# A change to a kernel

A Trainium2 kernel in raw Bass for eight cores. Each change is traced through the code before it is run; then its result is given, and at the end why.

## The inputs

From the reference program:

~~~python
kernel_name = 'mk_adaln_attn_ffn_d1_seqx_r4_9bdb05'
~~~

The reference program's inputs, by name, type and shape, before any split over the cores:

~~~text
x: float32 [4, 512, 512]
cond_2048: float32 [4, 512]
L0_cond_W_ih: float32 [512, 1536]
L0_cond_W_hh: float32 [512, 1536]
L0_cond_b_ih: float32 [1536]
L0_cond_b_hh: float32 [1536]
L0_attn_w_q_a: float32 [512, 384]
L0_attn_q_a_ln: float32 [384]
L0_attn_w_q_b: float32 [384, 3072]
L0_attn_w_kv_a: float32 [512, 192]
L0_attn_kv_a_ln: float32 [128]
L0_attn_w_kv_b: float32 [128, 4096]
L0_attn_w_out: float32 [2048, 512]
L0_cond2_rms_weight: float32 [512]
L0_cond2_Wk: float32 [512, 512]
L0_cond2_Wo: float32 [512, 512]
L0_cond2_ln_gamma: float32 [512]
L0_cond2_ln_beta: float32 [512]
L0_ffn_W_up: float32 [2048, 512]
L0_ffn_W_gate: float32 [2048, 512]
L0_ffn_W_down: float32 [512, 2048]
~~~

## The kernel

This version passes the check below. Parts that the changes do not touch are left out, as marked.

~~~python
from contextlib import ExitStack
import concourse.bass as bass
import numpy as np
from concourse import mybir
F32 = mybir.dt.float32
F16 = mybir.dt.float16
BF16 = mybir.dt.bfloat16
ACT = mybir.ActivationFunctionType
ALU = mybir.AluOpType
AX_X = mybir.AxisListType.X
NCORES = 8
P = 128
B, T, D = 4, 512, 512
HALVES = NCORES // B
C = D // P
NT = T // P
NH = 16
QL, KL = 384, 128
DN, DR, DV = 128, 64, 128
QC = QL // P
F = 2048
FT = F // P
TO = T // HALVES
NO = TO // P
NBLK, BLK = 8, T // 8
QSCALE = float(1.0 / np.sqrt(DN + DR))
RMS_EPS = 1e-6
TERN_EPS = 1e-8
UP = 64.0
PRODUCTS = ((0, 0), (0, 1), (1, 0))
LOW = 4096.0
RZ = 2 * D
TW = 512
NPIECE = 3 * C * F // TW
HALF_P = P // 2
WIDTHS = (P, HALF_P)
TILES = [(0, P)] + [(start, HALF_P) for start in range(P, T, HALF_P)]
UNITS = [(q, tuple(range(h, h + P // width))) for q, (_, width) in enumerate(TILES) for h in range(0, NH, P // width)]
NU = len(UNITS)
FIRST = [next(g for g, unit in enumerate(UNITS) if unit[0] == q) for q in range(len(TILES))]
FIRST_UNIT = 14
PACE = {P: 3, HALF_P: 6, "last": 5}
PHASES = {P: dict(project_rope=0, project=1, copy_q=1, rotate=1, scores_latent=3, scores_rope=3, row_max=3, exponent=4,
                  normalise=4, turn_probs=6, copy_probs=6, values=8, copy_o=8, output=11),
          HALF_P: dict(project_rope=1, project=2, copy_q=2, rotate=1, scores_latent=4, scores_rope=5, row_max=5,
                       exponent=6, normalise=6, turn_probs=8, copy_probs=8, values=12, copy_o=12, output=15),
          "last": dict(project_rope=0, project=2, copy_q=2, rotate=1, scores_latent=4, scores_rope=5, row_max=5,
                       exponent=6, normalise=6, turn_probs=8, copy_probs=8, values=11, copy_o=11, output=13)}
AT_END = {P: {2: dict(output=14), 1: dict(values=11, copy_o=11, output=14)},
          HALF_P: {2: dict(output=14), 1: dict(values=14, copy_o=14, output=17)}, "last": {}}
WARM = 4
WARM_LATENTS = (8, 4, 14, 6)
WARM_DRAIN = (2, 4, 8)
WARM_MIX = (4, 24, 8, 6)
TERN_AFTER = (22, 38, NPIECE)
def flat(x):
    return x.rearrange("p a b -> p (a b)")
def rope_leads(g):
    return len(UNITS[g][1]) > 1 or UNITS[g][1][0] % 2 == 0
def ropes_until(g):
    return sum(rope_leads(i) for i in range(g + 1))
def background():
    parts = {}
    at = 0
    for g, (q, _) in enumerate(UNITS[:FIRST[-1]]):
        pace = "last" if q == len(TILES) - 2 else TILES[q][1]
        if g == FIRST[q]:
            at = max(at, sum(TILES[q]) + FIRST_UNIT)
        phases = {**PHASES[pace], **AT_END[pace].get(FIRST[q + 1] - g, {})}
        for name, phase in phases.items():
            parts.setdefault(at + phase, []).append((name, g))
        if g + 1 in FIRST:
            parts.setdefault(at + phases["output"], []).append(("add_attention", g))
            parts.setdefault(at + phases["output"] + 1, []).append(("sum_blocks", g))
        at += PACE[pace]
    return parts
def key_chunks(q):
    end = sum(TILES[q])
    return [(k, min(P, end - k * P)) for k in range((end + P - 1) // P)]
def build(nc, a):
    tern_scratch = nc.dram_tensor("tern_scratch", [3, P, C * F], F16, kind="Internal").ap()
    with ExitStack() as ctx:
        def sem(name):
            return ctx.enter_context(nc.semaphore(name))
        def sb(stack, name, shape, dt=F32):
            return stack.enter_context(nc.sbuf_tensor(name, shape, dt))
        bank = [ctx.enter_context(nc.psum_tensor(f"bank{i}", [P, 512], F32)) for i in range(8)]
# ... lines 88 to 106 left out
def recurrence_and_attention(nc, a, tern_scratch, sem, sb, bank, ident, ones, minus_half, x1_t, block_parts, w_scale, late,
# ... lines 108 to 133 left out
    hist = sb("hist", [P, C, T])
    bias_rows = flat(hist[:])[0:1, 0:2 * RZ].rearrange("p (i n) -> p i n", i=2)
    fold_in = sb("fold_in", [P, 2, QL + KL + DV + D])
    fold_flat = flat(fold_in[:])
    prob, prob_t = (fold_flat[:, i * 2 * T:(i + 1) * 2 * T].rearrange("p (s n) -> p s n", s=2) for i in range(2))
    w_rope_in = sb("w_rope_in", [P, 2, QC * P])
    mix_in = flat(w_rope_in[:])[:, 0:D]
    block_t = sb("block_t", [P, C, NBLK])
    w_rope = sb("w_rope", [P, NH // 2, 2, QC * P], F16)
    raw = sb("raw", [P, 2, TW])
    abs_part = sb("abs_part", [P, 3, NPIECE // 3])
    abs_sum = sb("abs_sum", [P, 3])
    limits = sb("limits", [P, 2, 3])
    below = sb("below", [P, TW])
    tern_piece = sb("tern_piece", [P, TW], F16)
    kv_t, k_rot = x_t[:, 0], x_t[:, 1]
    kv_rows = x_t[:, 2].rearrange("p (k n) -> p k n", k=NT)
    lat_raw = x_t[:, 3].rearrange("p (m n) -> p m n", m=QC + 1)
    w_qa = sb("w_qa", [P, C, QL])
    w_kva = sb("w_kva", [P, C, 2 * P])
    rope = sb("rope", [P, T])
    rope_q = sb("rope_q", [P, 2, T])
    dup = sb("dup", [P, P])
    ident_bf = sb("ident_bf", [P, P], BF16)
    causal = sb("causal", [P, sum(WIDTHS)], BF16)
    ln_q = sb("ln_q", [P, QC])
    ln_kv = sb("ln_kv", [P, 1])
    lat_sq = sb("lat_sq", [P, QC + 1, P])
    def rz_full(tile, s):
        return below[:] if tile == 0 and s == 1 else flat(lat_sq[:])
    rms = sb("rms", [P, 2])
    rms_diag = sb("rms_diag", [P, 2, P])
    k_turned = sb("k_turned", [P, P])
    q_lat = sb("q_lat", [P, QC, P])
    q_parts = rz_bias[:, 0:QL].bitcast(F16).rearrange("p (s m n) -> p s m n", s=2, m=QC)
    o_parts = rz_bias[:, QL:QL + 2 * P].bitcast(F16).rearrange("p (v s n) -> p v s n", v=2, s=2)
    q_t = sb("q_t", [P, 2, P])
    q_rot = sb("q_rot", [P, 2, P])
    negmax = sb("negmax", [P, 2])
    row_sum = sb("row_sum", [P, 2])
    row_inv = sb("row_inv", [P, 2])
    rz_bank, n_bank, y_bank, q_bank, s_bank, turn_bank, rope_bank, o_bank = bank
# ... lines 176 to 181 left out
    ld_raw = [sem("ld_raw0"), sem("ld_raw1")]
# ... lines 183 to 195 left out
    abs_total, abs_mm, limit_step = sem("abs_total"), sem("abs_mm"), sem("limit_step")
    below_done, tern_done = sem("below_done"), sem("tern_done")
    tern_stored = sem("tern_stored")
# ... lines 199 to 206 left out
    ms_done, rms_done, krot_done, lat_done = sem("ms_done"), sem("rms_done"), sem("krot_done"), sem("lat_done")
    diag_done, rms_mm = sem("diag_done"), sem("rms_mm")
    kvr_mm, kvr_done = sem("kvr_mm"), sem("kvr_done")
    rope_mm, rot_done, proj_mm, q_copied = sem("rope_mm"), sem("rot_done"), sem("proj_mm"), sem("q_copied")
    s_mm, max_done, exp_done, inv_done, norm_done = (sem("s_mm"), sem("max_done"), sem("exp_done"), sem("inv_done"),
                                                     sem("norm_done"))
    tr_mm, pt_done, pv_mm, o_done, y_mm, x1_done = (sem("tr_mm"), sem("pt_done"), sem("pv_mm"), sem("o_done"),
                                                    sem("y_mm"), sem("x1_done"))
    RZ_STEP = [None] + [5 + 8 * (i - 1) for i in range(1, 2 * NT)]
    N_STEP = [None] + [RZ_STEP[-1] + 8 + C * (i - 1) for i in range(1, NT)]
    FOLD_STEP = N_STEP[-1] + C
    FOLD_PACE = 3
    ABS_STEP = 20
    MIX_STEP, MIX_PACE = FOLD_STEP + FOLD_PACE * NH + 12, 3
    LATENTS = 14
    LIMIT_STEP = ABS_STEP + 2 * NPIECE + 2
    START = {start + width: q for q, (start, width) in enumerate(TILES[:-1])}
    def latent_at(t):
        for r in range(1, LATENTS):
            if t - r in START:
                return START[t - r], r
        return None, None
    parts_at = background()
    n_terms = n_bank[:, 0:6 * C].rearrange("p (m s) -> p m s", s=6)
    N_CONST = 7
    N_ATT = 10
    with nc.Block() as block:
        @block.sync
        def _(sp):
            sp.dma_start(x_t[:, :, 0:P], a["x_t"][:, :, 0:P]).then_inc(ld_x[0], 16)
            def load_whh(c):
                sp.dma_start(w_raw[:, c], a["w_hh"][:, c]).then_inc(ld_whh[c], 16)
            def load_wih(c):
                sp.dma_start(w_ih[:, c], a["w_ih"][:, c]).then_inc(ld_wih[c], 16)
            load_whh(0)
            load_wih(0)
            for i, name in enumerate(("rz_bias", "rz_bias2")):
                sp.dma_start(bias_rows[:, i], a[name]).then_inc(ld_const, 16)
            for dst, src in ((ident, "ident"), (onehot, "onehot"), (n_bias, "n_bias"), (h0, "h0"), (hn_bias, "hn_bias")):
# ... lines 246 to 266 left out
            for name, dst in small.items():
                sp.dma_start(dst[:], a[name]).then_inc(ld_small, 16)
            sp.wait_ge(rope_out, NH // 2)
            for i in range(2 * C):
                if i > 0:
                    sp.wait_ge(mix_out, i)
                sp.dma_start(mix_in, a[("wk_t", "wo_t")[i // C]][:, i % C]).then_inc(ld_mix, 16)
            sp.wait_ge(tern_stored, 16 * NPIECE)
            sp.wait_ge(r_and_s, 2 * T)
            sp.wait_ge(n_put, T)
            for w in range(3):
                sp.dma_start(tern[w], tern_scratch[w]).then_inc(ld_tern[w], 16)
        @block.tensor
        def _(pe):
            def gi_rz(tile, s, c):
                if c == 0 and tile > 0:
                    pe.wait_ge(gi_full, 2 * tile + s - 1)
                for half in range(2):
                    mm = pe.matmul((q_bank, y_bank)[s][half * HALF_P:half * HALF_P + HALF_P, :],
                                   x_t[:, c, tile * HALF_P:tile * HALF_P + HALF_P],
                                   w_ih[:, c, s * 512:s * 512 + 512], start=(c == 0), stop=(c == C - 1),
                                   skip_group_check=True)
                if c == C - 1:
                    mm.then_inc(gi_rz_mm, 1)
            def gi_n(tile, m):
                if tile * C + m >= 2:
                    pe.wait_ge(gi_n_done, tile * C + m - 1)
                for c in range(C):
                    mm = pe.matmul((rope_bank, s_bank)[m % 2][:, 0:P], w_ih[:, c, RZ + m * P:RZ + m * P + P],
                                   x_t[:, c, tile * P:tile * P + P], start=(c == 0), stop=(c == C - 1))
                mm.then_inc(gi_n_mm, 1)
            def fold_qk(head):
                pe.wait_ge(ld_fold[head % 2], head // 2 * 16 + 16)
                if head == 0:
                    pe.wait_ge(gi_full, 4 * NT)
                else:
                    pe.wait_ge(qk_out, head)
                for m in range(QC):
                    mm = pe.matmul(q_bank[:, m * P:m * P + P], fold_in[:, head % 2, m * P:m * P + P],
                                   fold_in[:, head % 2, QL:QL + KL], start=True, stop=True)
                mm.then_inc(qk_mm, 1)
            def fold_vo(head, half):
                if half == 0 and head == 0:
                    pe.wait_ge(gi_n_done, C * NT)
                elif half == 0:
                    pe.wait_ge(vo_out, head)
                cols = slice(half * D // 2, half * D // 2 + D // 2)
                mm = pe.matmul(rope_bank[:, cols], fold_in[:, head % 2, QL + KL:QL + KL + DV],
                               fold_in[:, head % 2, QL + KL + DV:][:, cols], start=True, stop=True)
                if half == 1:
                    mm.then_inc(vo_mm, 1)
            def gate_inputs(t):
                if t > 0:
                    pe.wait_ge(turned, 3 * t)
                if t % HALF_P == 0:
                    pe.wait_ge(gi_rz_done, 2 * (t // HALF_P) + 2)
                for j in range(4):
                    pe.matmul(rz_bank[32 * j:32 * j + 2, 0:2 * P], onehot[:, t % HALF_P, :],
                              rz_in[:, t // HALF_P, j * 2 * P:j * 2 * P + 2 * P], start=True, stop=False,
                              skip_group_check=True)
# ... lines 327 to 351 left out
            def latent_q(q, m):
                start, width = TILES[q]
                if m == 0:
                    pe.wait_ge(h_kept, start + width)
                    if q == 0:
                        pe.wait_ge(qk_out, NH)
                        pe.wait_ge(vo_out, NH)
                        pe.wait_ge(ld_att, 16 * N_ATT)
                    else:
# ... lines 361 to 366 left out
            def latent_kv(q, i):
                start, width = TILES[q]
                if i == 0 and q > 0:
                    pe.wait_ge(rot_done, FIRST[q])
                for c in range(C):
                    mm = pe.matmul(rope_bank[:, i * P:i * P + width], w_kva[:, c, i * P:i * P + P],
                                   hist[:, c, start:start + width], start=(c == 0), stop=(c == C - 1))
                if i == 1:
                    mm.then_inc(lat_mm, 1)
            def square_sums(q):
                width = TILES[q][1]
                pe.wait_ge(sq_done, 2 * q + 2)
                if q > 0:
                    pe.wait_ge(o_done, FIRST[q])
                else:
                    pe.wait_ge(limit_step, 1)
                for m in range(QC):
                    pe.matmul(o_bank[0:width, 0:1], lat_sq[:, m, 0:width], ones[:, 0:1], start=(m == 0),
                              stop=(m == QC - 1))
                pe.matmul(o_bank[0:width, 1:2], lat_sq[:, QC, 0:width], ones[:, 0:1], start=True, stop=True
                          ).then_inc(ss_mm, 1)
            def spread_rms(q):
                width = TILES[q][1]
                pe.wait_ge(diag_done, 2 * q + 2)
                for i in range(2):
                    mm = pe.matmul(o_bank[:, i * P:i * P + width], ones[0:width, :], rms_diag[0:width, i, 0:width],
                                   start=True, stop=True)
                mm.then_inc(rms_mm, 1)
            def spread_keys(q):
                width = TILES[q][1]
                pe.wait_ge(raw_done, 3 * q + 3)
                pe.matmul(rope_bank[:, 2 * P:2 * P + width], dup[:], k_turned[:, 0:width], start=True, stop=True
                          ).then_inc(dup_mm, 1)
            def value_rows(q):
                start, width = TILES[q]
                pe.wait_ge(lat_done, 4 * q + 1)
                if q > 0:
                    pe.wait_ge(pt_done, FIRST[q])
                first, end = start // P * P, start + width
                pe.transpose(turn_bank[0:end - first, 0:P], kv_t[:, first:end], ident[:]).then_inc(kvr_mm, 1)
            def project_rope(g):
                q, heads = UNITS[g]
                width = TILES[q][1]
                if g == FIRST[q]:
                    pe.wait_ge(krot_done, q + 1)
                    pe.wait_ge(qlat_parts, q + 1)
                    if q == 0:
                        pe.wait_ge(rope_out, NH // 2)
                else:
                    pe.wait_ge(rot_done, g)
# ... lines 417 to 423 left out
            def project(g):
                q, heads = UNITS[g]
                width = TILES[q][1]
                if g > FIRST[q]:
                    pe.wait_ge(q_copied, g)
                for i, head in enumerate(heads):
                    for m in range(QC):
                        for n, (w, part) in enumerate(PRODUCTS):
                            mm = pe.matmul(q_bank[:, i * width:i * width + width], wqk[:, head, w, m * P:m * P + P],
                                           q_parts[:, part, m, 0:width], start=(m == 0 and n == 0),
                                           stop=(m == QC - 1 and n == 2))
                mm.then_inc(proj_mm, 1)
            def scores_latent(g):
                q, _ = UNITS[g]
                start, width = TILES[q]
                end = start + width
                pe.wait_ge(q_copied, g + 1)
                if g > 0:
                    pe.wait_ge(exp_done, g)
                pe.matmul(s_bank[:, 0:end], q_t[:, g % 2], kv_t[:, 0:end], start=True, stop=False,
                          skip_group_check=True)
            def scores_rope(g):
                q, _ = UNITS[g]
                start, width = TILES[q]
                end, mask = start + width, sum(w for w in WIDTHS if w > width)
                pe.wait_ge(rot_done, g + 1)
                pe.matmul(s_bank[:, start:end], ident_bf[:], causal[:, mask:mask + width], start=False, stop=False,
                          skip_group_check=True)
                pe.matmul(s_bank[:, 0:end], q_rot[:, g % 2], k_rot[:, 0:end], start=False, stop=True,
                          skip_group_check=True).then_inc(s_mm, 1)
            def turn_probs(g):
                q, _ = UNITS[g]
                pe.wait_ge(norm_done, g + 1)
                if g == FIRST[q]:
                    pe.wait_ge(kvr_done, q + 1)
                if g > 0:
                    pe.wait_ge(pt_done, g)
                for k, rows in key_chunks(q):
                    tr = pe.transpose(turn_bank[0:rows, k * P:k * P + P], prob[:, g % 2, k * P:k * P + rows], ident[:])
                tr.then_inc(tr_mm, 1)
            def values(g):
                q, _ = UNITS[g]
                pe.wait_ge(pt_done, g + 1)
                if g == FIRST[q]:
                    pe.wait_ge(lat_done, 4 * q + 4)
                else:
                    pe.wait_ge(o_done, g)
                chunks = key_chunks(q)
                for k, rows in chunks:
                    mm = pe.matmul(o_bank[:, 0:P], kv_rows[0:rows, k, :], prob_t[0:rows, g % 2, k * P:k * P + P],
                                   start=(k == 0), stop=(k == len(chunks) - 1))
                mm.then_inc(pv_mm, 1)
# ... lines 476 to 489 left out
            def stay_warm(out, moving, count):
                for _ in range(count):
                    pe.matmul(out, onehot[:, 0, 0:1], moving, start=False, stop=False, skip_group_check=True)
            def between(t):
# ... lines 494 to 505 left out
                if t == LIMIT_STEP + 1:
                    pe.wait_ge(abs_total, 1)
                    pe.matmul(o_bank[:, 0:3], ones[:], abs_sum[:], start=True, stop=True).then_inc(abs_mm, 1)
                q, r = latent_at(t)
                if r in (1, 2, 3):
# ... lines 511 to 571 left out
            def warm(count):
                stay_warm(rz_bank[0:1, 0:2 * P], wqk[:, 0, 0, 0:2 * P], count)
# ... lines 574 to 603 left out
        def _(act):
            def split_high(c):
                act.wait_ge(ld_whh[c], 16)
                act.activation(w_high[:, c], w_raw[:, c], ACT.Copy).then_inc(w_split[0], 1)
            def split_low(c):
                act.wait_ge(w_split[1], c + 1)
                act.activation(w_low[:, c], w_raw[:, c], ACT.Copy, scale=LOW).then_inc(w_split[2], 1)
            def gi_n(tile, m):
                act.wait_ge(gi_n_mm, tile * C + m + 1)
                banks = (rope_bank, s_bank, turn_bank, o_bank) if tile == 0 else (rope_bank, s_bank) * 2
                act.activation(n_in[:, tile * P:tile * P + P, m], banks[m][:, 0:P], ACT.Identity,
                               scale=2 * UP, bias=n_bias[:, m:m + 1]).then_inc(gi_n_done, 1)
            def gi_high_part(tile, s):
                act.wait_ge(gi_full, 2 * tile + s + 1)
                act.activation(rz_in[:, tile, s * 512:s * 512 + 512], rz_full(tile, s), ACT.Copy).then_inc(gi_high, 1)
            def step(t):
                act.wait_ge(r_pre, t + 1)
                act.activation(n_coef[:, :, 3], pre[:, 0], ACT.Tanh, scale=0.5 / UP).then_inc(r_and_s, 1)
                act.wait_ge(z_pre, t + 1)
                act.activation(h_coef[:, :, 2], pre[:, 1], ACT.Tanh, scale=-0.5 / UP).then_inc(z_gate, 1)
                act.wait_ge(n_pre, t + 1)
                act.activation(h_arg[:, :, 1:4:2], n_sum[:, :, 5].unsqueeze(2).to_broadcast([P, C, 2]), ACT.Tanh,
                               scale=0.5 / UP).then_inc(n_gate, 1)
                if (t + 1) % P == 0 and t + 1 < T:
                    act.wait_ge(gi_n_done, ((t + 1) // P) * C + C)
                if t + 1 < T:
                    put_n(t + 1)
            def put_n(t):
                act.activation(n_terms[:, :, 5], n_in[:, t], ACT.Copy).then_inc(n_put, 1)
            def abs_sums(i):
                act.wait_ge(ld_raw[i % 2], i // 2 * 16 + 16)
                act.activation(below[:], raw[:, i % 2], ACT.Abs,
                               accum_out=abs_part[:, i // (NPIECE // 3), i % (NPIECE // 3):i % (NPIECE // 3) + 1]
                               ).then_inc(abs_done, 1)
            def squares(q, i):
                width = TILES[q][1]
                act.wait_ge(raw_done, 3 * q + i + 1)
                if q > 0:
                    act.wait_ge(ss_mm, q)
                ms = slice(0, QC) if i == 0 else slice(QC, QC + 1)
                act.activation(lat_sq[:, ms, 0:width], lat_raw[:, ms, 0:width], ACT.Square).then_inc(sq_done, 1)
            def keep_keys(q):
                start, width = TILES[q]
                act.wait_ge(dup_mm, q + 1)
                act.activation(k_rot[:, start:start + width], rope_bank[:, 2 * P:2 * P + width], ACT.Copy
                               ).then_inc(krot_done, 1)
            def keep_value_rows(q):
                rows = key_chunks(q)[-1][1]
                act.wait_ge(kvr_mm, q + 1)
                if q > 0:
                    act.wait_ge(pv_mm, FIRST[q])
                act.activation(kv_rows[0:rows, TILES[q][0] // P, :], turn_bank[0:rows, 0:P], ACT.Copy
                               ).then_inc(kvr_done, 1)
            def copy_q(g):
                act.wait_ge(proj_mm, g + 1)
                if g >= 2:
                    act.wait_ge(s_mm, g - 1)
                act.activation(q_t[:, g % 2], q_bank[:, 0:P], ACT.Copy, scale=QSCALE / UP).then_inc(q_copied, 1)
            def exponent(g):
                end = sum(TILES[UNITS[g][0]])
                act.wait_ge(max_done, g + 1)
                if g >= 2:
                    act.wait_ge(tr_mm, g - 1)
                act.activation(prob[:, g % 2, 0:end], s_bank[:, 0:end], ACT.Exp, bias=negmax[:, g % 2:g % 2 + 1],
                               accum_out=row_sum[:, g % 2:g % 2 + 1]).then_inc(exp_done, 1)
            def query_high(q):
                width = TILES[q][1]
                act.wait_ge(lat_done, 4 * q + 4)
                act.activation(q_parts[:, 0, :, 0:width], q_lat[:, :, 0:width], ACT.Copy).then_inc(qlat_high, 1)
            def output_high(g):
                act.wait_ge(pv_mm, g + 1)
                if g >= 2:
                    act.wait_ge(y_mm, g - 1)
                act.activation(o_parts[:, g % 2, 0], o_bank[:, 0:P], ACT.Copy).then_inc(o_high, 1)
# ... lines 678 to 774 left out
        def _(dve):
            def split_rest(c):
                dve.wait_ge(w_split[0], c + 1)
                dve.tensor_tensor(w_raw[:, c], w_raw[:, c], w_high[:, c], ALU.subtract).then_inc(w_split[1], 1)
            def gi_rz(tile, s):
                dve.wait_ge(gi_rz_mm, 2 * tile + s + 1)
                if tile > 0:
                    dve.wait_ge(gi_rz_done, 2 * tile + s)
                dve.tensor_tensor(rz_full(tile, s), (q_bank, y_bank)[s][:], rz_bias[:, s * 512:s * 512 + 512], ALU.add
                                  ).then_inc(gi_full, 1)
            def gi_low_part(tile, s):
                dve.wait_ge(gi_high, 2 * tile + s + 1)
                low = rz_in[HALF_P:, tile, s * 512:s * 512 + 512]
                dve.tensor_tensor(low, rz_full(tile, s)[HALF_P:, :], low, ALU.subtract).then_inc(gi_rz_done, 1)
            def step(t):
                def gate(i, signal):
                    dve.wait_ge(turned, 3 * t + 1 + 2 * i)
                    dve.tensor_tensor(pre[:, i], turn[:, i, :, 0], turn[:, i, :, 1], ALU.add).then_inc(signal, 1)
                dve.wait_ge(rz_mm, t + 1)
                dve.wait_ge(h_put, t + 1)
                dve.transpose(flat(turn[:, 0]), rz_bank[:, 0:P]).then_inc(turned, 1)
                dve.transpose(flat(turn[:, 1, 0:C // 2]), rz_bank[:, P:P + HALF_P]).then_inc(turned, 1)
                gate(0, r_pre)
                dve.transpose(flat(turn[:, 1, C // 2:]), rz_bank[:, P + HALF_P:2 * P]).then_inc(turned, 1)
                gate(1, z_pre)
                dve.wait_ge(r_and_s, 2 * t + 2)
# ... lines 801 to 808 left out
                dve.wait_ge(h_done, 2 * t + 3)
                dve.tensor_tensor(h_parts[:, :, 4], h_full[:, :, 4], h_parts[:, :, 5], ALU.subtract).then_inc(h_low, 1)
                dve.tensor_scalar(h_arg[:, :, 0:3:2], h_full[:, :, 4].unsqueeze(2).to_broadcast([P, C, 2]), 1.0 / UP, None,
                                  ALU.mult).then_inc(h_put, 1)
                dve.tensor_scalar(hist[:, :, t], h_full[:, :, 4], 1.0 / UP, None, ALU.mult).then_inc(h_kept, 1)
            def keep_latents(q, i):
                start, width = TILES[q]
                dve.wait_ge(lat_mm, 2 * q + (0 if i == 0 else 1) + 1)
                if i == 0:
                    dve.tensor_copy(lat_raw[:, 0:QC, 0:width],
                                    q_bank[:, 0:QL].rearrange("p (m n) -> p m n", m=QC)[:, :, 0:width]
                                    ).then_inc(raw_done, 1)
                elif i == 1:
                    dve.tensor_copy(lat_raw[:, QC, 0:width], rope_bank[:, 0:width]).then_inc(raw_done, 1)
                else:
                    dve.tensor_tensor(k_turned[:, 0:width], rope_bank[:, P:P + width], rope[:, start:start + width],
                                      ALU.mult).then_inc(raw_done, 1)
            def mean_squares(q):
                rows = TILES[q][1]
                dve.wait_ge(ss_mm, q + 1)
                for i, width in enumerate((QL, KL)):
                    dve.tensor_scalar(rms[0:rows, i:i + 1], o_bank[0:rows, i:i + 1], 1.0 / width, RMS_EPS, ALU.mult,
                                      ALU.add).then_inc(ms_done, 1)
            def rms_on_diagonal(q):
                width = TILES[q][1]
                dve.wait_ge(rms_done, q + 1)
                for i in range(2):
                    dve.tensor_scalar(rms_diag[0:width, i, 0:width], ident[0:width, 0:width], rms[0:width, i:i + 1], None,
                                      ALU.mult).then_inc(diag_done, 1)
            def scale_latents(q):
                start, width = TILES[q]
                dve.wait_ge(rms_mm, q + 1)
                dve.scalar_tensor_tensor(kv_t[:, start:start + width], lat_raw[:, QC, 0:width], ln_kv[:, 0:1],
                                         o_bank[:, P:P + width], ALU.mult, ALU.mult).then_inc(lat_done, 1)
                for m in range(QC):
                    dve.scalar_tensor_tensor(q_lat[:, m, 0:width], lat_raw[:, m, 0:width], ln_q[:, m:m + 1],
                                             o_bank[:, 0:width], ALU.mult, ALU.mult).then_inc(lat_done, 1)
            def query_low(q):
                width = TILES[q][1]
                dve.wait_ge(qlat_high, q + 1)
                dve.tensor_tensor(q_parts[:, 1, :, 0:width], q_lat[:, :, 0:width], q_parts[:, 0, :, 0:width],
                                  ALU.subtract).then_inc(qlat_parts, 1)
            def rotate(g):
                q, heads = UNITS[g]
                start, width = TILES[q]
# ... lines 854 to 862 left out
                mul.then_inc(rot_done, 1)
            def row_max(g):
                end = sum(TILES[UNITS[g][0]])
                dve.wait_ge(s_mm, g + 1)
                dve.tensor_reduce(negmax[:, g % 2:g % 2 + 1], s_bank[:, 0:end], AX_X, ALU.max, negate=True
                                  ).then_inc(max_done, 1)
            def normalise(g):
                end = sum(TILES[UNITS[g][0]])
                dve.wait_ge(exp_done, g + 1)
                dve.reciprocal(row_inv[:, g % 2:g % 2 + 1], row_sum[:, g % 2:g % 2 + 1]).then_inc(inv_done, 1)
                dve.wait_ge(inv_done, g + 1)
                dve.tensor_scalar(prob[:, g % 2, 0:end], prob[:, g % 2, 0:end], row_inv[:, g % 2:g % 2 + 1], None,
                                  ALU.mult).then_inc(norm_done, 1)
            def copy_o(g):
                dve.wait_ge(o_high, g + 1)
                dve.tensor_tensor(o_parts[:, g % 2, 1], o_bank[:, 0:P], o_parts[:, g % 2, 0], ALU.subtract
                                  ).then_inc(o_done, 1)
            def add_attention(q):
                start, width = TILES[q]
                dve.wait_ge(y_mm, FIRST[q + 1] if q + 1 < len(TILES) else NU)
                dve.scalar_tensor_tensor(x1_t[:, :, start:start + width],
                                         y_bank[:, 0:C * width].rearrange("p (c n) -> p c n", c=C), 1.0 / UP,
                                         x1_t[:, :, start:start + width], ALU.mult, ALU.add).then_inc(x1_done, 1)
            def sum_blocks(q):
                start, width = TILES[q]
                dve.wait_ge(x1_done, q + 1)
                for n in range(NBLK):
                    if start < n * BLK + BLK <= start + width:
                        dve.tensor_reduce(block_t[:, :, n:n + 1], x1_t[:, :, n * BLK:n * BLK + BLK], AX_X, ALU.add
                                          ).then_inc(blocks_summed, 1)
            def between(t):
                for tile in range(1, 2 * NT):
                    for s in range(2):
                        if t == RZ_STEP[tile] + C * s + C - 1:
                            gi_rz(tile, s)
                        elif t == RZ_STEP[tile] + C * s + C:
                            gi_low_part(tile, s)
                head, k = divmod(t - FOLD_STEP, FOLD_PACE)
                if 0 <= head < NH:
                    if k == 0:
                        dve.wait_ge(qk_high, head + 1)
                        dve.scalar_tensor_tensor(wqk[:, head, 1], q_bank[:, 0:QL], UP, wqk[:, head, 0], ALU.mult,
                                                 ALU.subtract).then_inc(qk_out, 1)
                        if head % 2 == 0:
                            pair = head // 2
                            dve.wait_ge(rope_high, pair + 1)
                            dve.scalar_tensor_tensor(w_rope[:, pair, 1], w_rope_in[:, pair % 2], UP, w_rope[:, pair, 0],
                                                     ALU.mult, ALU.subtract).then_inc(rope_out, 1)
                    elif k == 2:
                        dve.wait_ge(vo_high, head + 1)
                        dve.scalar_tensor_tensor(wvo[:, head, 1], rope_bank[:], UP, wvo[:, head, 0], ALU.mult,
                                                 ALU.subtract).then_inc(vo_out, 1)
                if t == LIMIT_STEP - 1:
                    dve.wait_ge(abs_done, NPIECE)
                    dve.tensor_reduce(abs_sum[:], abs_part[:], AX_X, ALU.add).then_inc(abs_total, 1)
                if t == LIMIT_STEP + 1:
                    dve.wait_ge(abs_mm, 1)
                    dve.tensor_scalar(w_scale[:], o_bank[:, 0:3], 1.0 / (D * F), TERN_EPS, ALU.mult, ALU.add
                                      ).then_inc(limit_step, 1)
                    dve.wait_ge(limit_step, 1)
                    for i, factor in enumerate((0.5, -0.5)):
                        dve.tensor_scalar(limits[:, i, :], w_scale[:], factor, None, ALU.mult).then_inc(limit_step, 1)
                i, k = divmod(t - MIX_STEP, MIX_PACE)
                if 0 <= i < 2 * C and k == 0:
                    dve.wait_ge(mix_high, i + 1)
                    dve.scalar_tensor_tensor(mix_w[i // C][:, i % C, 1], mix_in, UP, mix_w[i // C][:, i % C, 0], ALU.mult,
                                             ALU.subtract).then_inc(mix_out, 1)
                q, r = latent_at(t)
                if r == 3:
                    keep_latents(q, 0)
                elif r == 5:
                    keep_latents(q, 1)
                    keep_latents(q, 2)
                elif r == 8:
                    mean_squares(q)
# ... lines 938 to 966 left out
            dve.wait_ge(n_bias_done, 1)
            dve.tensor_scalar(n_bias[:], n_bias[:], UP, None, ALU.mult).then_inc(n_bias_done, 1)
            dve.wait_ge(cleared, 1)
            dve.tensor_scalar(h_parts[:, :, 6], h0[:], UP / LOW, None, ALU.mult)
            dve.tensor_scalar(h_parts[:, :, 5], h0[:], UP, None, ALU.mult).then_inc(h_done, 1)
            dve.tensor_copy(h_arg[:, :, 0:3:2], h0[:].unsqueeze(2).to_broadcast([P, C, 2])).then_inc(h_put, 1)
            dve.wait_ge(h_done, 1)
# ... lines 974 to 997 left out
            for v in range(FIRST[-1], NU + 2):
# ... lines 999 to 1002 left out
                if FIRST[-1] <= v - 1 < NU:
                    normalise(v - 1)
                if FIRST[-1] <= v - 2:
                    copy_o(v - 2)
            add_attention(last)
            sum_blocks(last)
            dve.wait_ge(blocks_high, 1)
            dve.tensor_tensor(block_parts[:, 1], block_t[:], block_parts[:, 0], ALU.subtract)
        @block.gpsimd
        def _(pool):
            def load_raw(i, k):
                w, n = divmod(i, NPIECE // 3)
                pool.dma_start(raw[:, k % 2], a["ffn"][w, :, n * TW:n * TW + TW]).then_inc(ld_raw[k % 2], 16)
            def ternary(i):
                w, n = divmod(i, NPIECE // 3)
                k = NPIECE + i
                pool.wait_ge(ld_raw[k % 2], k // 2 * 16 + 16)
                pool.tensor_scalar(below[:], raw[:, k % 2], limits[:, 1, w:w + 1], None, ALU.is_lt
                                   ).then_inc(below_done, 1)
                pool.tensor_scalar(raw[:, k % 2], raw[:, k % 2], limits[:, 0, w:w + 1], None, ALU.is_gt
                                   ).then_inc(below_done, 1)
                pool.wait_ge(below_done, 2 * i + 2)
                if i > 0:
                    pool.wait_ge(tern_stored, i * 16)
                pool.tensor_tensor(tern_piece[:], raw[:, k % 2], below[:], ALU.subtract).then_inc(tern_done, 1)
                pool.wait_ge(tern_done, i + 1)
                pool.dma_start(tern_scratch[w, :, n * TW:n * TW + TW], tern_piece[:]
                               ).then_inc(tern_stored, 16)
                if i + 2 < NPIECE:
                    load_raw(i + 2, k + 2)
            def roots(q):
                rows = TILES[q][1]
                pool.wait_ge(ms_done, 2 * q + 2)
                pool.tensor_tensor(rms[0:rows], rms[0:rows], minus_half[0:rows, 0:1].to_broadcast([rows, 2]), ALU.pow
                                   ).then_inc(rms_done, 1)
            pool.memset(ones[:], 1.0).then_inc(filled, 1)
            pool.memset(minus_half[:], -0.5).then_inc(filled, 1)
            for i in range(NPIECE):
                if i >= 2:
                    pool.wait_ge(abs_done, i - 1)
                load_raw(i, i)
            for i in range(2):
                pool.wait_ge(abs_done, NPIECE - 1 + i)
                load_raw(i, NPIECE + i)
            pool.wait_ge(limit_step, 3)
            pool.wait_ge(filled, 2)
            for q in range(len(TILES)):
                roots(q)
                if q < len(TERN_AFTER):
                    for i in range(TERN_AFTER[q - 1] if q else 0, TERN_AFTER[q]):
                        ternary(i)
            pool.wait_ge(tern_stored, NPIECE * 16)
def mixing_and_expert(nc, a, sem, sb, bank, ident, ones, minus_half, x1_t, block_parts, w_scale, tern, ld_tern, mix_w,
                      small, ld_small):
    up_w = tern[0].rearrange("p (c e) -> p c e", c=C)
    gate_w = tern[1].rearrange("p (c e) -> p c e", c=C)
    down_w = tern[2].rearrange("p (t d) -> p t d", t=FT)
    key_w, query, gamma_t, beta_t, half_pick = (small[n] for n in ("key_w", "query", "gamma_t", "beta_t", "half_pick"))
    key_terms = sb("key_terms", [P, C, 2, NBLK])
    rms = sb("key_rms", [P, NBLK])
    score = sb("score", [P, NBLK])
    weight = sb("weight", [P, NBLK])
    stat = sb("stat", [P, 3])
# ... lines 1066 to 1095 left out
    N_SMALL = 5
    with nc.Block() as block:
        @block.sync
        def _(sp):
            for c in range(C):
                sp.wait_ge(y_scaled, c + 1)
                sp.dma_start(a["out"][:, c], y_out[:, c]).then_inc(y_stored, 16)
            sp.wait_ge(y_stored, 16 * C)
        @block.tensor
        def _(pe):
            def project_blocks(out, w):
                for m in range(C):
                    for c in range(C):
                        for n, (part, block_part) in enumerate(PRODUCTS):
                            mm = pe.matmul(out[:, m * NBLK:m * NBLK + NBLK], w[:, c, part, m * P:m * P + P],
                                           block_parts[:, block_part, c, :], start=(c == 0 and n == 0),
                                           stop=(c == C - 1 and n == 2))
                return mm
            def stay_warm(count):
                for _ in range(count):
                    pe.matmul(bank[3][:, 0:TO], mix_w[0][:, 0, 0, 0:P], mix_w[0][:, 0, 0, 0:TO], start=True, stop=True)
# ... lines 1117 to 1141 left out
            pe.wait_ge(diag_done, NO)
            pe.matmul(rstd_bank[:, 0:TO], ones[:], flat(rstd_diag[:]), start=True, stop=True).then_inc(rstd_mm, 1)
            stay_warm(WARM_MIX[3])
            def expand(e):
                up, gate = bank[4 + 2 * (e % 2)], bank[5 + 2 * (e % 2)]
                for w, weights, out in ((0, up_w, up), (1, gate_w, gate)):
                    if e == 0:
                        pe.wait_ge(ld_tern[w], 16)
                    for half, part in enumerate((x_hi, x_lo)):
                        for c in range(C):
                            if e == 0 and w == 0:
                                pe.wait_ge((xhi_done, xlo_done)[half], c + 1)
                            mm = pe.matmul(out[:, 0:TO], weights[:, c, e * P:e * P + P], part[:, c, :],
                                           start=(c == 0 and half == 0), stop=(c == C - 1 and half == 1))
                mm.then_inc(up_mm, 1)
            def contract(e):
                for half, part in enumerate((h_hi, h_lo)):
                    pe.wait_ge((hhi_done, hlo_done)[half], e + 1)
                    for c in range(C):
                        mm = pe.matmul(bank[c][:, 0:TO], down_w[:, e, c * P:c * P + P], part[:, e % 2, :],
                                       start=(e == 0 and half == 0), stop=(e == FT - 1 and half == 1))
                mm.then_inc(down_mm, 1)
# ... lines 1164 to 1174 left out
        def _(act):
# ... lines 1176 to 1178 left out
            act.wait_ge(proj_mm, 1)
            act.activation(flat(proj_t[:]), proj_bank[:, 0:C * NBLK], ACT.Copy, scale=1.0 / UP).then_inc(proj_copied, 1)
            act.wait_ge(scored, 1)
            act.activation(weight[:], score[:], ACT.Exp, bias=stat[:, 0:1], accum_out=stat[:, 1:2]).then_inc(exp_done, 1)
# ... lines 1183 to 1199 left out
        def _(dve):
            steps = [0]
            def step(ins):
                steps[0] += 1
                ins.then_inc(dve_step, 1)
                dve.wait_ge(dve_step, steps[0])
            dve.wait_ge(ld_small, 16 * N_SMALL)
            step(dve.scalar_tensor_tensor(query[:], query[:], 1.0 / UP, key_w[:], ALU.mult, ALU.mult))
            dve.tensor_scalar(x_own[:], x1_t[:, :, 0:TO], half_pick[:, 0:1], None, ALU.mult).then_inc(own_done, 1)
            dve.wait_ge(keys_mm, 1)
            dve.wait_ge(key_sq, 1)
# ... lines 1211 to 1215 left out
            def centre(c):
                dve.scalar_tensor_tensor(xc[:, c, :], mean_bank[:, 0:TO], -1.0 / D, x_own[:, c, :], ALU.mult, ALU.add
                                         ).then_inc(xc_done, 1)
# ... lines 1219 to 1226 left out
            step(dve.tensor_tensor(score[:], sums_bank[:, NBLK:2 * NBLK], rms[:], ALU.mult))
            dve.tensor_reduce(stat[:, 0:1], score[:], AX_X, ALU.max, negate=True).then_inc(scored, 1)
            dve.wait_ge(proj_sums_mm, 1)
            step(dve.scalar_tensor_tensor(proj_t[:], proj_sum_bank[:, 0:NBLK].unsqueeze(1).to_broadcast([P, C, NBLK]),
# ... lines 1231 to 1246 left out
            for q in range(NO):
                dve.tensor_scalar(rstd_diag[:, q], ident[:], rstd[:, q:q + 1], None, ALU.mult).then_inc(diag_done, 1)
            dve.wait_ge(rstd_mm, 1)
            dve.wait_ge(sq_done, C)
# ... lines 1251 to 1254 left out
            for c in range(C):
                dve.wait_ge(xhi_done, c + 1)
                dve.scalar_tensor_tensor(x_lo[:, c, :], xc[:, c, :], beta_t[:, c:c + 1], x_hi[:, c, :], ALU.add,
                                         ALU.subtract).then_inc(xlo_done, 1)
            for e in range(FT):
                dve.wait_ge(silu_done, e + 1)
# ... lines 1261 to 1271 left out
        @block.gpsimd
        def _(pool):
            pool.wait_ge(mean_sq, 1)
            pool.tensor_tensor(rms[:], rms[:], minus_half[:, 0:1].to_broadcast([P, NBLK]), ALU.pow).then_inc(key_rms, 1)
            pool.wait_ge(var_done, 1)
            pool.tensor_tensor(rstd[:], rstd[:], minus_half[:, 0:1].to_broadcast([P, NO]), ALU.pow
                               ).then_inc(rstd_done, 1)
def _tables():
    eye = np.eye(P, dtype=np.float32)
    half = np.arange(P) % DR
# ... lines 1282 to 1286 left out
    return {
        "ident": eye,
        "onehot": np.stack([np.zeros((P, HALF_P)), UP * np.tile(np.eye(HALF_P), (2, 1))], axis=2).astype(np.float16),
# ... lines 1290 to 1296 left out
def kernel(x, cond_2048, L0_cond_W_ih, L0_cond_W_hh, L0_cond_b_ih, L0_cond_b_hh, L0_attn_w_q_a, L0_attn_q_a_ln,
# ... lines 1298 to 1302 left out
    def np32(v):
        return np.ascontiguousarray(np.asarray(v))
    def tiles(w):
        return w.reshape(-1, P, w.shape[-1]).transpose(1, 0, 2)
    def state_tiles(w):
        return w.reshape(4, C, 32, w.shape[-1]).transpose(0, 2, 1, 3).reshape(P, C, w.shape[-1])
    def gate_cols(w):
        rows = w.shape[0]
        r, z, n = (w[:, g * D:(g + 1) * D] for g in range(3))
        rz = np.stack([r.reshape(rows, 4, P), z.reshape(rows, 4, P)], axis=2).reshape(rows, RZ)
        return np.concatenate([rz, n.reshape(rows, 4, C, 32).transpose(0, 2, 1, 3).reshape(rows, D)], axis=1)
# ... lines 1314 to 1329 left out
    def rotary(w):
        return np.concatenate([w[..., 0::2], w[..., 1::2], w[..., 1::2], w[..., 0::2]], axis=-1)
# ... lines 1332 to 1345 left out
    def own(core):
        b, half = divmod(core, HALVES)
        pick = np.zeros((P, HALVES), np.float32)
        pick[:, half] = 1
        return {"x_t": x[b].T.reshape(C, P, T).transpose(1, 0, 2),
                "h0": cond[b].reshape(4, C, 32).transpose(0, 2, 1).reshape(P, C), "half_pick": pick}
# ... lines 1352 to 1354 left out
    aps = {k: nc.dram_tensor(f"in_{k}", v.shape, mybir.dt.from_np(v.dtype), kind="ExternalInput").ap()
           for k, v in maps[0].items()}
    aps["out"] = nc.dram_tensor("out_0", [P, C, TO], F32, kind="ExternalOutput").ap()
# ... lines 1358 to 1362 left out
~~~

## The check

Each version is built for the chip and then run in the instruction-level simulator with its race detector on. The run must end, and the outputs must be finite and agree with the reference within bounds. A version can fail by a data race, a semaphore race, a deadlock, NaN or inf, wrong values, a read of memory that it has not written, or a refusal by the build. The simulator fills memory that was never written with NaN and refuses most reads of bytes that still belong to an earlier tile. The race detector takes semaphore waits and drains, with what follows from them, as order. Queue order serves between TensorE's matmuls and transposes, except in the row-tile case below; on another engine it does not order a compute instruction's write after an earlier compute instruction's read, whatever the distance. It also counts as data races, when nothing orders them, two engines on one PSUM bank and 32-partition quadrant, reads included; two matmuls from different row tiles of one tiling mode into one bank and quadrant; and two Pool instructions in which different Q7 cores both read or both write the same 16 partitions, the cores being counted from each operand's start partition. A wait on an engine's compute instruction covers its earlier compute instructions. Most reads of SBUF or PSUM bytes last written under another tensor's name are refused, padding included.

## Change 1, to the kernel above

~~~diff
--- before.py
+++ after.py
@@ -52,7 +52,7 @@
 WARM_LATENTS = (8, 4, 14, 6)
 WARM_DRAIN = (2, 4, 8)
 WARM_MIX = (4, 24, 8, 6)
-TERN_AFTER = (22, 38, NPIECE)
+HALF_TW = TW // 2
 def flat(x):
     return x.rearrange("p a b -> p (a b)")
 def rope_leads(g):
@@ -144,8 +144,9 @@
     abs_part = sb("abs_part", [P, 3, NPIECE // 3])
     abs_sum = sb("abs_sum", [P, 3])
     limits = sb("limits", [P, 2, 3])
-    below = sb("below", [P, TW])
-    tern_piece = sb("tern_piece", [P, TW], F16)
+    abs_out = sb("abs_out", [P, TW])
+    below = [abs_out[:, i * HALF_TW // 2:(i + 1) * HALF_TW // 2].bitcast(F16) for i in range(2)]
+    tern_piece = [abs_out[:, TW // 2:].bitcast(F16), sb("tern_piece", [P, TW], F16)[:]]
     kv_t, k_rot = x_t[:, 0], x_t[:, 1]
     kv_rows = x_t[:, 2].rearrange("p (k n) -> p k n", k=NT)
     lat_raw = x_t[:, 3].rearrange("p (m n) -> p m n", m=QC + 1)
@@ -160,7 +161,7 @@
     ln_kv = sb("ln_kv", [P, 1])
     lat_sq = sb("lat_sq", [P, QC + 1, P])
     def rz_full(tile, s):
-        return below[:] if tile == 0 and s == 1 else flat(lat_sq[:])
+        return abs_out[:] if tile == 0 and s == 1 else flat(lat_sq[:])
     rms = sb("rms", [P, 2])
     rms_diag = sb("rms_diag", [P, 2, P])
     k_turned = sb("k_turned", [P, P])
@@ -216,10 +217,11 @@
     N_STEP = [None] + [RZ_STEP[-1] + 8 + C * (i - 1) for i in range(1, NT)]
     FOLD_STEP = N_STEP[-1] + C
     FOLD_PACE = 3
-    ABS_STEP = 20
+    ABS_STEP = 2
     MIX_STEP, MIX_PACE = FOLD_STEP + FOLD_PACE * NH + 12, 3
     LATENTS = 14
     LIMIT_STEP = ABS_STEP + 2 * NPIECE + 2
+    LIMITS_SET = 3
     START = {start + width: q for q, (start, width) in enumerate(TILES[:-1])}
     def latent_at(t):
         for r in range(1, LATENTS):
@@ -227,6 +229,22 @@
                 return START[t - r], r
         return None, None
     parts_at = background()
+    def vector_has_work(t):
+        if any(name in ("copy_o", "normalise", "row_max", "rotate", "add_attention", "sum_blocks")
+               for name, _ in parts_at.get(t, ())):
+            return True
+        head, k = divmod(t - FOLD_STEP, FOLD_PACE)
+        if 0 <= head < NH and k != 1:
+            return True
+        i, k = divmod(t - MIX_STEP, MIX_PACE)
+        if 0 <= i < 2 * C and k == 0:
+            return True
+        return latent_at(t)[1] in (3, 5, 8, 9, 11, 12)
+    TERN_AT = [t for t in range(LIMIT_STEP + 2, T) if not vector_has_work(t)][:2 * NPIECE + 1]
+    assert len(TERN_AT) == 2 * NPIECE + 1
+    tern_at = {t: j for j, t in enumerate(TERN_AT)}
+    def pieces_before(t):
+        return sum(TERN_AT[2 * i + 2] < t for i in range(NPIECE))
     n_terms = n_bank[:, 0:6 * C].rearrange("p (m s) -> p m s", s=6)
     N_CONST = 7
     N_ATT = 10
@@ -632,7 +650,7 @@
                 act.activation(n_terms[:, :, 5], n_in[:, t], ACT.Copy).then_inc(n_put, 1)
             def abs_sums(i):
                 act.wait_ge(ld_raw[i % 2], i // 2 * 16 + 16)
-                act.activation(below[:], raw[:, i % 2], ACT.Abs,
+                act.activation(abs_out[:], raw[:, i % 2], ACT.Abs,
                                accum_out=abs_part[:, i // (NPIECE // 3), i % (NPIECE // 3):i % (NPIECE // 3) + 1]
                                ).then_inc(abs_done, 1)
             def squares(q, i):
@@ -883,6 +901,28 @@
                 dve.scalar_tensor_tensor(x1_t[:, :, start:start + width],
                                          y_bank[:, 0:C * width].rearrange("p (c n) -> p c n", c=C), 1.0 / UP,
                                          x1_t[:, :, start:start + width], ALU.mult, ALU.add).then_inc(x1_done, 1)
+            def ternary(j):
+                if j > 0:
+                    i, half = divmod(j - 1, 2)
+                    at = slice(half * HALF_TW, half * HALF_TW + HALF_TW)
+                    w = i // (NPIECE // 3)
+                    if half == 0 and i >= 2:
+                        dve.wait_ge(tern_stored, 16 * (i - 1))
+                    dve.wait_ge(below_done, j)
+                    dve.scalar_tensor_tensor(tern_piece[i % 2][:, at], raw[:, i % 2, at], limits[:, 0, w:w + 1],
+                                             below[(j - 1) % 2], ALU.is_gt, ALU.subtract).then_inc(tern_done, 1)
+                if j < 2 * NPIECE:
+                    i, half = divmod(j, 2)
+                    at = slice(half * HALF_TW, half * HALF_TW + HALF_TW)
+                    w = i // (NPIECE // 3)
+                    if j == 0:
+                        dve.wait_ge(limit_step, LIMITS_SET)
+                    if j >= 2:
+                        dve.wait_ge(tern_done, j - 1)
+                    if half == 0:
+                        dve.wait_ge(ld_raw[i % 2], (NPIECE + i) // 2 * 16 + 16)
+                    dve.tensor_scalar(below[j % 2], raw[:, i % 2, at], limits[:, 1, w:w + 1], None, ALU.is_lt
+                                      ).then_inc(below_done, 1)
             def sum_blocks(q):
                 start, width = TILES[q]
                 dve.wait_ge(x1_done, q + 1)
@@ -922,6 +962,8 @@
                     dve.wait_ge(limit_step, 1)
                     for i, factor in enumerate((0.5, -0.5)):
                         dve.tensor_scalar(limits[:, i, :], w_scale[:], factor, None, ALU.mult).then_inc(limit_step, 1)
+                if t in tern_at:
+                    ternary(tern_at[t])
                 i, k = divmod(t - MIX_STEP, MIX_PACE)
                 if 0 <= i < 2 * C and k == 0:
                     dve.wait_ge(mix_high, i + 1)
@@ -1013,23 +1055,12 @@
             def load_raw(i, k):
                 w, n = divmod(i, NPIECE // 3)
                 pool.dma_start(raw[:, k % 2], a["ffn"][w, :, n * TW:n * TW + TW]).then_inc(ld_raw[k % 2], 16)
-            def ternary(i):
+            def store_ternary(i):
                 w, n = divmod(i, NPIECE // 3)
-                k = NPIECE + i
-                pool.wait_ge(ld_raw[k % 2], k // 2 * 16 + 16)
-                pool.tensor_scalar(below[:], raw[:, k % 2], limits[:, 1, w:w + 1], None, ALU.is_lt
-                                   ).then_inc(below_done, 1)
-                pool.tensor_scalar(raw[:, k % 2], raw[:, k % 2], limits[:, 0, w:w + 1], None, ALU.is_gt
-                                   ).then_inc(below_done, 1)
-                pool.wait_ge(below_done, 2 * i + 2)
-                if i > 0:
-                    pool.wait_ge(tern_stored, i * 16)
-                pool.tensor_tensor(tern_piece[:], raw[:, k % 2], below[:], ALU.subtract).then_inc(tern_done, 1)
-                pool.wait_ge(tern_done, i + 1)
-                pool.dma_start(tern_scratch[w, :, n * TW:n * TW + TW], tern_piece[:]
-                               ).then_inc(tern_stored, 16)
+                pool.wait_ge(tern_done, 2 * i + 2)
+                pool.dma_start(tern_scratch[w, :, n * TW:n * TW + TW], tern_piece[i % 2]).then_inc(tern_stored, 16)
                 if i + 2 < NPIECE:
-                    load_raw(i + 2, k + 2)
+                    load_raw(i + 2, NPIECE + i + 2)
             def roots(q):
                 rows = TILES[q][1]
                 pool.wait_ge(ms_done, 2 * q + 2)
@@ -1044,13 +1075,14 @@
             for i in range(2):
                 pool.wait_ge(abs_done, NPIECE - 1 + i)
                 load_raw(i, NPIECE + i)
-            pool.wait_ge(limit_step, 3)
             pool.wait_ge(filled, 2)
+            stored = 0
             for q in range(len(TILES)):
+                ready = pieces_before(sum(TILES[q]) + 8) if q < len(TILES) - 1 else NPIECE
+                for i in range(stored, ready):
+                    store_ternary(i)
+                stored = ready
                 roots(q)
-                if q < len(TERN_AFTER):
-                    for i in range(TERN_AFTER[q - 1] if q else 0, TERN_AFTER[q]):
-                        ternary(i)
             pool.wait_ge(tern_stored, NPIECE * 16)
 def mixing_and_expert(nc, a, sem, sb, bank, ident, ones, minus_half, x1_t, block_parts, w_scale, tern, ld_tern, mix_w,
                       small, ld_small):
~~~

### Trace

1. The diff, hunk by hunk.
   - `TERN_AFTER` goes; `HALF_TW` = 256 arrives.
   - `below` becomes `abs_out`, fp32 [128, 512], whose first half holds two fp16 views `below[0..1]` and whose second half is `tern_piece[0]`; `tern_piece[1]` is its own tensor.
   - `rz_full(0, 1)` and `abs_sums` use `abs_out`.
   - `ABS_STEP` goes from 20 to 2; `LIMITS_SET` is added.
   - `vector_has_work`, `TERN_AT`, `tern_at` and `pieces_before` are new.
   - `ternary` moves from Pool to the Vector engine, in half pieces, on `below_done`, `tern_done`, `tern_stored`, `ld_raw` and `limit_step`.
   - Vector `between` calls it at listed steps.
   - Pool keeps `store_ternary`, the reloads and `roots`, and loses its own waits on `ld_raw`, `limit_step`, `below_done` and per-store `tern_stored`.

2. Views. `NPIECE` = 3·4·2048/512 = 48. `below[0]` is fp32 columns 0:128, so 256 fp16; `below[1]` is 128:256; `tern_piece[0]` is 256:512, so 512 fp16. The three are disjoint and all carry the name `abs_out`. Net space does not grow: `tern_piece` keeps one [128, 512] fp16 tensor. The sizes match `at`, which is 256 wide.

3. Does the earlier `ABS_STEP` let Scalar overwrite `abs_out` while Vector's `gi_low_part(0, 1)` still reads it? `gate_inputs(0)` has `pe.wait_ge(gi_rz_done, 2 * (t // HALF_P) + 2)`, so step 0 of the recurrence follows that read. Scalar's `step(t)` waits `r_pre`, which Vector raises after `rz_mm`, hence after it. The call site of `abs_sums` is left out, but with `ABS_STEP` = 2 its steps lie after step 0. Tiles 1 and up use `lat_sq`. That closes it.

4. The limits. `LIMIT_STEP` = 2 + 96 + 2 = 100. Vector reduces at 99 behind `dve.wait_ge(abs_done, NPIECE)`, TensorE writes `o_bank[:, 0:3]` at 101, and Vector reads it behind `abs_mm`. The first later user, `square_sums(0)`, comes after t = 128 and waits `limit_step` 1. The earlier user, `gi_n` of tile 0, ends with `gi_n_done` before the recurrence can consume it. No clash shows.

5. First trips of `TERN_AT`. `FOLD_STEP` = 73, and fold steps up to 120 leave only k = 1 free. So j = 0..5 fall at t = 104, 107, 110, 113, 116, 119; then 121 to 130, 132, 134, 135 give j = 6..18. Are there 97 free steps at all? Tile 0's units start at 142 with pace 3 and residues 1, 0, 1, 2, so nothing is free while they are dense. Half tiles start at 206, 270, 334, 398 with pace 6 and busy residues 1, 5, 0, leaving about 30 free steps per 64. Roughly 25 early steps plus three such tiles exceed 97, so the assertion holds.

6. Vector hazards on `below`. At j = 2 the code waits `below_done` 2, runs the subtract for half 1 of piece 0 (`tern_done` = 2), then waits `tern_done` ≥ 1 before writing `below[0]`, last read by the subtract that made `tern_done` 1. At j = 96 only the final subtract runs. Read after write uses `below_done` ≥ j. Both directions are closed. The first write into `abs_out` follows all Scalar writes, through `abs_done` 48. The `scalar_tensor_tensor` takes fp32 and fp16 SBUF inputs, a [128, 1] scalar, all starting at partition 0; `limits` is covered by `limit_step` 3.

7. The `raw` slots. Loads k = 0, 2, …, 46 raise `ld_raw[0]` to 384; k = 48 raises it to 400. The wait for i = 0 is 48//2·16 + 16 = 400; for i = 1 also 400 on the other semaphore. Reload i + 2 goes to slot i % 2 after `pool.wait_ge(tern_done, 2 * i + 2)`, which covers both comparisons and subtracts of piece i. For i = 47 there is no reload. One load per slot semaphore is in flight, so these counts are unambiguous.

8. Deadlock between `roots` and the stores? Before `roots(0)` Pool stores the pieces with `TERN_AT[2i+2]` < 136, that is 2i + 2 ≤ 18, nine pieces. Vector raises `ms_done` at t = 136, after those subtracts. A later piece's load sits behind `roots(0)`, which Vector has by then released. Before the last roots all 48 are stored, and all were computed inside the loop. No cycle.

9. `tern_piece` reuse. The wait is `if half == 0 and i >= 2: dve.wait_ge(tern_stored, 16 * (i - 1))`. For i = 2 (j = 5) it asks for 16, meant as store 0. How many stores can have been issued? Store 1 needs only `pool.wait_ge(tern_done, 2 * i + 2)` = 4, which the subtract at j = 4 raises before Vector reaches j = 5. `store_ternary` has no wait on `tern_stored`; the removed Pool code had `pool.wait_ge(tern_stored, i * 16)` before each next piece. So stores 0 and 1 can be in flight together, both adding 16 to `tern_stored`.

10. Does anything else order store 0's completion before store 1's issue? The reload of piece 2 follows store 0 in Pool's program, and Vector waits for its arrival, but that is another transfer's completion, and it is awaited after the j = 4 subtract. The Trainium skill's DMA page says transfers on one queue do not complete in order, and that a count shared by two DMAs in flight can be filled by the later one's early engine increments. So `tern_stored` ≥ 16 can be met by a mixture of both stores, or by store 1 alone, while store 0 still reads `tern_piece[0]`.

11. Middle and last trips. At i = 20 the wait is 304 (stores 0..18) with store 19 possibly issued, guarded only by piece 19's own wait of 288 (stores 0..17): stores 18 and 19 are both open. At i = 47 the wait is 736, with stores 45 and 46 open. The ambiguity repeats on every trip. The final waits of 768 need every store and are sound; the SP loads of `tern` depend on those.

12. Weighing. Views, limits, `below`, `raw` and the step budget close. One fault remains: two DMA stores share `tern_stored` while Vector waits for the first only. Its missing order also leaves `tern_piece` overwritten without cover, but the first thing a checker meets is the wait that different increments can satisfy, at piece 2. The forecast is a semaphore race; a pass remains possible only if the checker takes stores of one queue as ordered in their increments.

Verdict before the run: it fails with a semaphore race (chance of passing: 22 in 100).

### Result

The version passed the check. It also gave the right result on a Trainium2 chip.

## Why change 1 passed

A near version failed with a data race:

~~~text
RaceCondition: Single-core race (core 0)
WRITE(abs_out) without proper synchronization with prior op READ(abs_out) which is DVE instruction #1282, but this WRITE is only synchronized with DVE instructions through #1278.
[cut]
~~~

From that version to this one:

~~~diff
--- before.py
+++ after.py
@@ -146,5 +146,5 @@
     limits = sb("limits", [P, 2, 3])
     abs_out = sb("abs_out", [P, TW])
-    below = abs_out[:, 0:HALF_TW // 2].bitcast(F16)
+    below = [abs_out[:, i * HALF_TW // 2:(i + 1) * HALF_TW // 2].bitcast(F16) for i in range(2)]
     tern_piece = [abs_out[:, TW // 2:].bitcast(F16), sb("tern_piece", [P, TW], F16)[:]]
     kv_t, k_rot = x_t[:, 0], x_t[:, 1]
@@ -910,6 +910,6 @@
                         dve.wait_ge(tern_stored, 16 * (i - 1))
                     dve.wait_ge(below_done, j)
-                    dve.scalar_tensor_tensor(tern_piece[i % 2][:, at], raw[:, i % 2, at], limits[:, 0, w:w + 1], below,
-                                             ALU.is_gt, ALU.subtract).then_inc(tern_done, 1)
+                    dve.scalar_tensor_tensor(tern_piece[i % 2][:, at], raw[:, i % 2, at], limits[:, 0, w:w + 1],
+                                             below[(j - 1) % 2], ALU.is_gt, ALU.subtract).then_inc(tern_done, 1)
                 if j < 2 * NPIECE:
                     i, half = divmod(j, 2)
@@ -918,7 +918,9 @@
                     if j == 0:
                         dve.wait_ge(limit_step, LIMITS_SET)
+                    if j >= 2:
+                        dve.wait_ge(tern_done, j - 1)
                     if half == 0:
                         dve.wait_ge(ld_raw[i % 2], (NPIECE + i) // 2 * 16 + 16)
-                    dve.tensor_scalar(below, raw[:, i % 2, at], limits[:, 1, w:w + 1], None, ALU.is_lt
+                    dve.tensor_scalar(below[j % 2], raw[:, i % 2, at], limits[:, 1, w:w + 1], None, ALU.is_lt
                                       ).then_inc(below_done, 1)
             def sum_blocks(q):
~~~

The rule from the check is that DVE queue order does not put a write after an earlier read; a wait or an explicit drain must. The tight spot is `ternary(j)`: its subtract reads one comparison result and the next `tensor_scalar` writes another straight after. Here they use `below[(j - 1) % 2]` and `below[j % 2]`. At j = 2, `dve.wait_ge(tern_done, j - 1)` asks for 1, so the j = 1 read of `below[0]` has completed before the rewrite.

The near version had a single `below` and no such wait. Its message names a READ of `abs_out` by DVE #1282 and a WRITE synchronized only through #1278: likely a subtract and the comparison behind it in one call.

The other risk is `tern_piece` reuse. Before piece i's first subtract, at j = 2i + 1, call j = 2i has waited on `ld_raw` for piece i's reload, which Pool issues after store i − 2. By the Trainium skill's DMA page, SWDGE posts on all 16 engines, and each increment lands only after that engine's earlier writes. The full reload count therefore implies store i − 2 has landed, so `16 * (i - 1)` is already met by stores 0 to i − 2. Whether the detector reasons this way is not shown.

The trace in hindsight. The forecast was wrong. Step 10 found the ordering and dismissed it: "that is another transfer's completion, and it is awaited after the j = 4 subtract". The await needs only to precede j = 5, and it does: `ternary(4)` waits `ld_raw[0]` ≥ 416, and the rewrite of `tern_piece[0]` comes one call later. `store_ternary` prints `load_raw(i + 2, NPIECE + i + 2)` right after the store, on the same Pool queue. The DMA page's warning about shared counts was applied without its strongly ordered increment.

Step 9 is right that stores 0 and 1 may overlap. Step 11 is wrong that 18 and 19 are both open at the wait for 304: the reload of piece 20 closes store 18. The same holds for store 45 at i = 47. Step 12's "missing order" for `tern_piece` falls with them. Step 6 closed the near version's fault correctly, and the step and semaphore counts in steps 5, 7 and 8 recount correctly.

To carry over. When stores share a semaphore and two can be in flight, check whether the waiting engine has already waited for a later full-count DMA of the same Pool queue before calling the count ambiguous. When a compare and a subtract are interleaved on VectorE, check that each scratch rewrite waits for the last read.
